# A change to a kernel

A Trainium2 kernel in raw Bass. Each change is traced through the code before it is run; then its result is given, and at the end why.

## The kernel

This version passes the check below. Parts that the changes do not touch are left out, as marked.

~~~python
from contextlib import ExitStack
import concourse.bass as bass
from concourse import mybir
ALU = mybir.AluOpType
ACT = mybir.ActivationFunctionType
AX = mybir.AxisListType.X
# ... lines 7 to 12 stand in the diff
KD = D // P
H, DH = 16, 16
N = B * T
GB = 4
# ... lines 17 to 20 left out
E0, E0S, E1 = 14, 2, 4
QW = 2 * T
# ... lines 23 to 28 stand in the diff
        return
    engine.wait_ge(sem, value)
# ... lines 31 to 37 left out
class Core:
    def __init__(self, nc, ctx):
# ... lines 40 to 46 stand in the diff
        self.g_x = self.sb("g_x", [P, 2], F32)
        self.g_f = self.sb("g_f", [P, 2], F32)
# ... lines 49 to 52 left out
        self.gate = self.sb("gate", [T, 2, B], F32)
        self.pos = self.sb("pos", [T, 2, B], mybir.dt.int32)
        self.rstd2 = self.sb("rstd2", [T, B], F32)
        self.ps = ctx.enter_context(nc.psum_tensor("ps", [P, 8, 512], F32))
    def sb(self, name, shape, dt, ctx=None):
        return (ctx or self.ctx).enter_context(self.nc.sbuf_tensor(name, shape, dt))
    def sem(self, name):
        self.sems.append(self.nc.alloc_semaphore(name=name))
        return self.sems[-1]
# ... lines 62 to 66 left out
def setup(nc, k, x, g_xattn, g_ffn):
    x_in, g_in, id_zero, id_done, tanh_done = (k.sem("setup_" + s) for s in
                                               ("x_in", "g_in", "id_zero", "id_done", "tanh"))
    with nc.Block() as block:
        @block.sync
        def _(sp):
            sp.dma_start(k.xs[:], x.rearrange("b t d -> t b d")).then_inc(x_in, 16)
# ... lines 74 to 77 left out
        def _(pool):
            nc.gpsimd.memset(k.ident[:], 0.0).then_inc(id_zero, 1)
            pool.wait_ge(id_zero, 1)
            nc.gpsimd.affine_select(out=k.ident[:], in_=k.ident[:], compare_op=ALU.not_equal, fill=1.0,
                                    base=0, pattern=[[-1, P]], channel_multiplier=1).then_inc(id_done, 1)
# ... lines 83 to 89 left out
def normalise(nc, k, name, rms=None, again=None):
    stats_done, var_done, root_done, rstd_done, xn_done, full, hi_done, lo_done, sq_done, sq_root, r_done, aux = (
        k.sem(f"{name}_{s}") for s in ("stats", "var", "root", "rstd", "xn", "full", "hi", "lo", "sq",
                                       "sqroot", "r", "aux"))
    with ExitStack() as ctx:
# ... lines 95 to 100 left out
        with nc.Block() as block:
            @block.vector
            def _(dve):
                nc.vector.memset(eps[:, 0:1], LN_EPS).then_inc(eps_set, 1)
                nc.vector.memset(eps[:, 1:2], RMS_EPS).then_inc(eps_set, 1)
                for b in range(B):
                    nc.vector.bn_stats(stats[:, b, :], k.xs[:, b, :]).then_inc(stats_done, 1)
# ... lines 108 to 138 left out
            def _(act):
# ... lines 140 to 142 left out
                if rms:
# ... lines 144 to 150 left out
                    nc.scalar.activation(rms[1][:], sums[:], ACT.Sqrt, bias=eps[:, 1:2],
                                         scale=1.0 / D).then_inc(sq_root, 1)
# ... lines 153 to 202 left out
        self.b, self.half, self.odd = b, half, odd
# ... lines 204 to 211 left out
def l0_attention(nc, k, ctxT, Wq, bq, Wk, bk, Wv, bv, Wo, bo, xd):
    with ExitStack() as ctx:
        sb = lambda name, shape, dt: k.sb("a0_" + name, shape, dt, ctx)
        sem = lambda name: k.sem("a0_" + name)
# ... lines 216 to 218 left out
        pair = sb("pair", [P, 2], F32)
# ... lines 220 to 227 left out
        with nc.Block() as block:
            @block.sync
            def _(sp):
# ... lines 231 to 233 left out
                for g in range(NG):
                    rows = slice(GB * g, GB * (g + 1))
                    sp.wait_ge(q_lo, (g + 1) * KD * 2)
                    for jj in range(JJ):
                        for a, part in ((0, 0), (1, 0), (2, 1)):
                            sp.dma_start(stkQ[32 * a:32 * a + 32, rows, :, jj, :],
                                         QS[32 * jj:32 * jj + 32, part, rows].rearrange("p b t h q -> p b t (h q)")).then_inc(q_in, 16)
                sp.wait_ge(q_in, NG * 3 * JJ * 16)
            @block.vector
            def _(dve):
                nc.vector.tensor_reduce(pair[:], k.ident[:].rearrange("p (h two d) -> p two h d", two=2, d=DH),
                                        mybir.AxisListType.XY, ALU.add).then_inc(pair_sum, 1)
                dve.wait_ge(pair_sum, 1)
                nc.vector.tensor_scalar(pair[:], pair[:], DH ** -0.5, None, ALU.mult).then_inc(pair_done, 1)
# ... lines 248 to 251 left out
                for g in range(NG):
                    rows = slice(GB * g, GB * (g + 1))
                    dve.wait_ge(q_copied, KD * (g + 1))
                    for t in range(KD):
                        q = qf[:, t, g * GT:(g + 1) * GT].rearrange("p (b q) -> p b q", q=T)
                        for h in range(2):
                            n = (g * KD + t) * 2 + h
                            nc.vector.tensor_scalar(QS[:, 0, rows, t, h, :], q, pair[:, h:h + 1], None, ALU.mult).then_inc(q_hi, 1)
                            dve.wait_ge(q_hi, n + 1)
                            nc.vector.scalar_tensor_tensor(QS[:, 1, rows, t, h, :], q, pair[:, h:h + 1],
                                                           QS[:, 0, rows, t, h, :], ALU.mult, ALU.subtract).then_inc(q_lo, 1)
# ... lines 263 to 295 left out
        mx = sb("mx", [T, 2, H], F32)
        cneg = sb("cneg", [HH, 2, 2, 2, T], BF16)
# ... lines 298 to 304 stand in the diff
        psMX = k.ps[:, 4:6, :]
        psPV = k.ps[:, 6, 0:T]
# ... lines 307 to 310 left out
        one_set, ones_in, v_ones, passed, zero_set = sem("oneset"), sem("onesin"), sem("vones"), sem("passed"), sem("zeroset")
        ctx_in = [sem(f"ctxin{i}") for i in range(2)]
        k_sp, k_pool = ([sem(f"kin{q}{i}") for i in range(4)] for q in ("sp", "pool"))
# ... lines 314 to 335 left out
        with nc.Block() as block:
            @block.sync
            def _(sp):
# ... lines 339 to 347 stand in the diff
                    sp.sem_inc(passed, 1)
                    sp.dma_start(ctxF[:, l.odd], ctxT[bass.ds(l.b, 1)].rearrange("b (t p) s -> p (b t) s", p=P))\
                        .then_inc(ctx_in[l.odd], 16)
                def place_maxima(n, half):
                    sp.wait_ge(turn_free, 2 * n.b + half + 1)
                    for part in range(2):
                        sp.dma_start(stkQ[96 + part:97 + part, bass.ds(n.b, 1), half].rearrange("o b j (h q) -> o (b j h) q", q=T),
# ... lines 355 to 456 left out
            def _(act):
                act.wait_ge(v_ones, 1)
                def emit(p, b, n, w, x, l):
                    for s in range(NJ):
                        row, g = (p, 2 + s // 2) if s < 4 else (b, s // 2 - 2)
                        if row is not None and s % 2 == 0:
                            act.wait_ge(pv_full, row.b * NH + g + 1)
                            nc.scalar.activation(oT[:], psPV, ACT.Copy).then_inc(o_copied, 1)
                        if w is not None and s % 2 == 0:
# ... lines 466 to 473 left out
                            else:
# ... lines 475 to 477 left out
                                nc.scalar.activation(V[:, w.slot, c0:c0 + nc_, :, 0:DH],
                                                     psP[:C, 0:nc_ * D].rearrange("p (c h d) -> p c h d", c=nc_, d=DH),
                                                     ACT.Copy).then_inc(v_free, 1)
# ... lines 481 to 484 left out
                        if s == 1:
                            for row in x:
                                act.wait_ge(ctx_in[row.odd], row.half * 16 + 16)
                                at_least(act, proj_full, row.b * TASKS - 2 * TASKS + TASKS)
                                nc.scalar.activation(ctxH[:, row.odd], ctxF[:, row.odd], ACT.Copy).then_inc(ctx_hi, 1)
                run(act, emit)
# ... lines 491 to 496 stand in the diff
                def emit(p, b, n, w, x, l):
# ... lines 498 to 509 left out
            def _(dve):
# ... lines 511 to 523 left out
                def finish(b, g):
# ... lines 525 to 527 left out
                    nc.vector.tensor_tensor(
                        attn[:, bass.ds(b.b, 1), g * QH * DH:(g + 1) * QH * DH].rearrange("p o (h d) -> p (o h) d", d=DH),
                        psO[:, :, 0:DH], rden[:, g % 2, :].unsqueeze(2).broadcast_to([T, QH, DH]), ALU.mult).then_inc(o_free, 1)
                def emit(p, b, n, w, x, l):
                    for s in range(NJ):
# ... lines 533 to 541 left out
                        if w is not None and s in (1, 3):
                            i = s // 2
                            dve.wait_ge(k_hi, w.b * KD + i + 1)
                            nc.vector.scalar_tensor_tensor(KS[:, w.odd, 1, i, :], psP[:, :S], bias[:, 1, i:i + 1],
                                                           KS[:, w.odd, 0, i, :], ALU.add, ALU.subtract).then_inc(k_free, 1)
                run(dve, emit)
        output_projection(nc, k, "a0", attn, bias[:, 2, :], wo, bo_b, ctx)
def output_projection(nc, k, name, attn, bv, wo, bo_b, ctx):
    aT = [k.sb(f"{name}_aT_{p}", [P, 2, KD, GT], BF16, ctx) for p in ("hi", "lo")]
    t_full, hi_done, lo_done, y_full, y_used, sum_done = (
# ... lines 552 to 606 left out
    def link(ins):
        count[0] += 1
        ins.then_inc(sem, 1)
        engine.wait_ge(sem, count[0])
# ... lines 611 to 620 left out
def route(nc, k, name, router_dram, E, gate, eps, factor, ctx, rms=None, affine=None):
    EP = max(E, 8)
    sb = lambda n_, shape, dt: k.sb(f"{name}_r_{n_}", shape, dt, ctx)
    sem = lambda n_: k.sem(f"{name}_r_{n_}")
# ... lines 625 to 627 left out
    iota_i, iota = sb("iotai", [T, EP], mybir.dt.int32), sb("iota", [T, EP], F32)
# ... lines 629 to 634 left out
        sem(s) for s in ("in", "iota", "parts", "sumsfull", "full", "expready", "exp", "step"))
    over = lambda ap: ap.unsqueeze(2).broadcast_to([T, B, EP])
    logits = k.ps[:T, 0, 0:B * E].rearrange("p (b e) -> p b e", e=E)
    with nc.Block() as block:
# ... lines 639 to 661 left out
        def _(dve):
# ... lines 663 to 667 left out
            if affine:
                scale, offset, rstd = affine
# ... lines 670 to 705 left out
            link(tt(red[:], m8[:, :, 0], m8[:, :, 1], ALU.add))
            link(ts(red[:], red[:], eps, None, ALU.add))
            link(nc.vector.reciprocal(red[:], red[:]))
            link(ts(red[:], red[:], factor, None, ALU.mult))
            for i in range(2):
                link(tt(pick[:, i], iota[:].unsqueeze(1).broadcast_to([T, B, EP]), over(idxf[:, :, i]), ALU.is_equal))
                link(tt(pick[:, i], pick[:, i], over(m8[:, :, i]), ALU.mult))
            link(tt(pick[:, 0], pick[:, 0], pick[:, 1], ALU.add))
            link(tt(gate[:, :, 0:E], pick[:, 0, :, 0:E], over_e(red[:]), ALU.mult))
SLOT_S = E0
class Load:
    def __init__(self, n, shared, e, slot):
        self.n, self.shared, self.e, self.slot = n, shared, e, slot
        self.scale = E0 + e if shared else e
# ... lines 720 to 723 left out
class Unit0:
    def __init__(self, u):
        self.u, self.odd = u, u % 2
        self.shared = u // SH if u < 2 * SH else None
        self.block = u - 2 * SH if self.shared is None else None
        self.part = u % SH if self.shared is not None else None
# ... lines 730 to 736 stand in the diff
        E = E0
        w1 = [sb(f"w1{p}", [P, E0 + 1, KD, HID], BF16) for p in ("hi", "lo")]
# ... lines 739 to 743 left out
        xg = sb("xg", [P, 3, D], F32)
# ... lines 745 to 748 left out
        yo = sb("yo", [P, 3, D], F32)
# ... lines 750 to 754 left out
        iota_i = sb("iotai", [T, 2 * E + NBLK], mybir.dt.int32)
        iota = sb("iota", [T, 2 * E + NBLK], F32)
        tri = sb("tri", [T, T], F32)
        trib = sb("trib", [T, 2, T], BF16)
        L, EX, tmp = (xg[:T, i, 0:B * E].rearrange("p (b e) -> p b e", e=E) for i in range(3))
        pick = sb("pick", [T, 2, B, E], F32)
        Mb = sb("Mb", [T, B + 1, E], BF16)
        top, gate = sb("top", [T, 2, B], F32), k.gate
        red, red2 = sb("red", [T, B], F32), sb("red2", [T, B], F32)
        cnt, nblk, incl, base = (sb(n_, [T, E], F32) for n_ in ("cnt", "nblk", "incl", "base"))
        cmp = yo[:T].rearrange("p i d -> p (i d)")
        ones_e = sb("ones", [T, E], F32)
        posf, pos = sb("posf", [T, 2, B], F32), k.pos
        bexf, bexp = sb("bexf", [1, NBLK], F32), sb("bexp", [1, NBLK], mybir.dt.int32)
        LOADS = l0_loads()
        units = [Unit0(u) for u in range(UNITS)]
# ... lines 771 to 777 stand in the diff
            sem(s) for s in ("rwin", "rin", "made", "tri", "w1hi", "w1lo", "w2hi", "w2lo", "epsset", "stats", "var", "root",
                             "step", "xndve", "xnact", "xfull", "xhi", "xlo", "rp", "logits", "expready", "exp", "mb",
                             "rank", "pos", "bexp", "scattered", "tfull", "thi", "tlo", "upfull", "act", "hhi", "hlo",
# ... lines 781 to 783 left out
        iota_e, iota_c, iota_b = iota[:, 0:E], iota[:, E:2 * E], iota[:, 2 * E:]
        logits = k.ps[:T, 6, 0:B * E].rearrange("p (b e) -> p b e", e=E)
        rank = k.ps[:T, 7, 0:(B + 1) * E].rearrange("p (b e) -> p b e", e=E)
        over_e = lambda ap: ap.unsqueeze(2).broadcast_to([T, B, E])
        RANK_AT = 3
        SCATTER_FROM, SCATTERS = 9, 5
        XG_AHEAD = 3
# ... lines 791 to 798 left out
        with nc.Block() as block:
            @block.sync
            def _(sp):
# ... lines 802 to 811 left out
                        sp.wait_ge(w2_lo, l.n - NRAW + 1)
                    sp.dma_start(raw2[:, i], s2[l.e].rearrange("(t p) n -> p t n", p=P)).then_inc(w_in2[i], 16)
# ... lines 814 to 830 stand in the diff
                nc.gpsimd.iota(iota_i[:, E:2 * E], pattern=[[P, E]], base=0, channel_multiplier=0).then_inc(made, 1)
                nc.gpsimd.iota(iota_i[:, 2 * E:], pattern=[[1, NBLK]], base=0, channel_multiplier=0).then_inc(made, 1)
                nc.gpsimd.memset(tri[:], 1.0).then_inc(tri_done, 1)
                pool.wait_ge(tri_done, 1)
                nc.gpsimd.affine_select(out=tri[:], in_=tri[:], compare_op=ALU.is_gt, fill=0.0, base=0,
                                        pattern=[[1, T]], channel_multiplier=-1).then_inc(tri_done, 1)
                def split2(l):
                    i = l.n % NRAW
                    pool.wait_ge(w_in2[i], 16 * (l.n // NRAW + 1))
                    pool.wait_ge(w2_hi, l.n + 1)
                    nc.gpsimd.tensor_tensor(w2[1][:, l.slot], raw2[:, i], w2[0][:, l.slot], ALU.subtract).then_inc(w2_lo, 1)
                for l in LOADS[:SCATTER_FROM]:
                    split2(l)
                pool.wait_ge(filled, 16)
                pool.wait_ge(pos_done, 1)
                pool.wait_ge(xn_act, B // 2)
# ... lines 847 to 860 stand in the diff
                    pe.wait_ge(xn_dve, (g + 1) * GB // 2)
# ... lines 862 to 865 left out
                    for i in range(GB):
                        for t in range(KD):
                            last = nc.tensor.transpose(k.ps[:, bank + t, i * T:(i + 1) * T],
                                                       k.xn[:, GB * g + i, t * P:(t + 1) * P], k.ident[:T, :T])
# ... lines 870 to 885 left out
                def turned(s):
                    b = s.block
                    pe.wait_ge(xg_in[b % 3], 16 * (b // 3 + 1))
                    at_least(pe, t_lo, b - 1)
                    for t in range(KD):
                        last = nc.tensor.transpose(k.ps[:, 6 + s.odd, t * P:(t + 1) * P], xg[:, b % 3, t * P:(t + 1) * P], k.ident[:])
                    last.then_inc(t_full, 1)
# ... lines 893 to 944 left out
            def _(act):
                act.wait_ge(var_done, B)
# ... lines 947 to 951 left out
                for b in range(0, B, 2):
                    nc.scalar.activation(k.xn[:, b, :], k.xs[:, b, :], ACT.Identity, bias=nmean[:, b:b + 1],
                                         scale=sc[:, b:b + 1]).then_inc(xn_act, 1)
                act.wait_ge(rw_in, 32)
                def split1(l):
# ... lines 957 to 960 left out
                    for t in range(KD):
                        nc.scalar.activation(w1[0][:, l.slot, t, :], raw1[:, i, t, :], ACT.Copy,
                                             scale=rw[:, l.scale, t:t + 1]).then_inc(w1_hi, 1)
                def high2(l):
                    i = l.n % NRAW
                    act.wait_ge(w_in2[i], 16 * (l.n // NRAW + 1))
                    nc.scalar.activation(w2[0][:, l.slot], raw2[:, i], ACT.Copy).then_inc(w2_hi, 1)
                split1(LOADS[0])
                high2(LOADS[0])
                for g in range(NG):
                    act.wait_ge(x_full, g + 1)
                    bank = 2 * (g % 2)
                    nc.scalar.activation(k.xT[0][:, :, cols(g)], k.ps[:, bank:bank + 2, :GT], ACT.Copy).then_inc(x_hi, 1)
# ... lines 974 to 978 left out
                def x_high(s):
                    act.wait_ge(t_full, s.block + 1)
                    at_least(act, up_full, s.u - 1)
                    nc.scalar.activation(xgT[0][:, s.odd], k.ps[:, 6 + s.odd, 0:KD * P].rearrange("p (t n) -> p t n", t=KD),
                                         ACT.Copy).then_inc(t_hi, 1)
                def silu(s):
# ... lines 985 to 988 left out
                    else:
                        nc.scalar.activation(hf[:].rearrange("p (o n) -> p o n", o=2), k.ps[:, 2 * s.odd:2 * s.odd + 2, 0:2 * QW],
# ... lines 991 to 999 stand in the diff
                        x_high(t)
# ... lines 1001 to 1012 left out
            def _(dve):
                link = linker(dve, step)
                tt, ts, stt = nc.vector.tensor_tensor, nc.vector.tensor_scalar, nc.vector.scalar_tensor_tensor
                nc.vector.memset(eps[:, 0:1], LN_EPS).then_inc(eps_set, 1)
                nc.vector.memset(eps[:, 1:2], RMS_EPS).then_inc(eps_set, 1)
                for b in range(B):
                    nc.vector.bn_stats(stats[:, b, :], k.xs[:, b, :]).then_inc(st_done, 1)
                for b in range(B):
                    dve.wait_ge(st_done, b + 1)
                    nc.vector.bn_aggr(k.mv[:, b, :], stats[:, b, :]).then_inc(var_done, 1)
                dve.wait_ge(made, 3)
                nc.vector.tensor_copy(iota[:], iota_i[:]).then_inc(made, 1)
# ... lines 1025 to 1032 left out
                dve.wait_ge(var_done, B)
# ... lines 1034 to 1039 left out
                stt(nmean[:], k.mv[:, :, 0], -1.0, sc[:], ALU.mult, ALU.mult).then_inc(norm_done, 1)
                for b in range(1, B, 2):
                    ts(k.xn[:, b, :], k.xs[:, b, :], k.mv[:, b, 0:1], sc[:, b:b + 1], ALU.subtract, ALU.mult).then_inc(xn_dve, 1)
# ... lines 1043 to 1057 left out
                def split2(l):
                    i = l.n % NRAW
                    dve.wait_ge(w_in2[i], 16 * (l.n // NRAW + 1))
                    dve.wait_ge(y_full, SH)
                    nc.vector.tensor_copy(w2[0][:, l.slot], raw2[:, i]).then_inc(last_hi, 1)
                    dve.wait_ge(last_hi, 1)
                    tt(w2[1][:, l.slot], raw2[:, i], w2[0][:, l.slot], ALU.subtract).then_inc(last_lo, 1)
                def choose():
# ... lines 1066 to 1070 left out
                    for i in range(2):
                        if i == 0:
                            link(ts(pick[:, 0], L, 0.0, None, ALU.is_equal))
                        else:
                            dve.wait_ge(exp_done, 1)
                            link(stt(L, pick[:, 0], -1e30, L, ALU.mult, ALU.add))
                            link(nc.vector.reduce_max(top[:, 1, :], L, AX))
                            link(tt(pick[:, 1], L, over_e(top[:, 1, :]), ALU.is_equal))
                        link(tt(tmp, pick[:, i], iota_e.unsqueeze(1).broadcast_to([T, B, E]), ALU.mult))
                        link(nc.vector.reduce_max(red[:], tmp, AX))
                        link(tt(pick[:, i], tmp, over_e(red[:]), ALU.is_equal))
                    tt(Mb[:, 0:B, :], pick[:, 0], pick[:, 1], ALU.add).then_inc(mb_done, 1)
                    link(tt(tmp, pick[:, 1], EX, ALU.mult))
                    link(nc.vector.reduce_sum(top[:, 1, :], tmp, AX))
                    link(nc.vector.reduce_sum(red[:], EX, AX))
                    link(stt(red[:], red[:], L0_GATE_EPS, top[:, 1, :], ALU.mult, ALU.add))
# ... lines 1087 to 1093 stand in the diff
                    grid = cmp[:, 0:E * E].rearrange("p (e j) -> p e j", j=E)
                    link(tt(grid, cnt[:].unsqueeze(2).broadcast_to([T, E, E]), iota_c.unsqueeze(1).broadcast_to([T, E, E]), ALU.is_gt))
                    link(nc.vector.reduce_sum(nblk[:], grid, AX))
                    link(nc.vector.tensor_tensor_scan(incl[:], ones_e[:], nblk[:], 0.0, ALU.mult, ALU.add))
                    link(tt(base[:], incl[:], nblk[:], ALU.subtract))
                    link(ts(base[:], base[:], float(P), None, ALU.mult))
                    link(tt(tmp, rank[:, 0:B, :], base[:].unsqueeze(1).broadcast_to([T, B, E]), ALU.add))
# ... lines 1101 to 1103 left out
                    nc.vector.tensor_copy(pos[:], posf[:]).then_inc(pos_done, 1)
                    of = cmp[0:1, 0:NBLK * E].rearrange("p (i e) -> p i e", e=E)
                    link(tt(of, iota_b[0:1].unsqueeze(2).broadcast_to([1, NBLK, E]),
                            incl[0:1].unsqueeze(1).broadcast_to([1, NBLK, E]), ALU.is_ge))
# ... lines 1108 to 1120 left out
                def add_shared(s):
                    dve.wait_ge(y_full, s.u + 1)
                    for q in range(2):
                        b = 2 * s.part + q
                        at_least(dve, ys_used, B * s.shared)
                        stt(k.xs[:, b, :], k.ps[:T, 4 + s.odd, q * D:(q + 1) * D], k.tg_f[:T, 0:1], k.xs[:, b, :],
                            ALU.mult, ALU.add).then_inc(ys_used, 1)
# ... lines 1128 to 1130 left out
                for s in range(-2, UNITS):
# ... lines 1132 to 1140 left out
                    if s == SH - 1:
                        split2(LOADS[-1])
# ... lines 1143 to 1147 left out
class Ready:
    def __init__(self, nc, k, ctx):
        sb = lambda name, shape, dt: k.sb("f1_" + name, shape, dt, ctx)
        self.w1 = [sb(f"w1{p}", [P, E1, KD, HID], BF16) for p in ("hi", "lo")]
        self.w2 = [sb(f"w2{p}", [P, E1, HM, D], BF16) for p in ("hi", "lo")]
        self.ln = sb("ln", [P, 2, E1, HM], F32)
# ... lines 1154 to 1160 stand in the diff
        NP = B // 2
        SCALE = D ** -0.5
# ... lines 1163 to 1170 left out
        W = [sb(f"W{p}", [P, KD, D + 1], BF16) for p in ("hi", "lo")]
        wcol = sb("wcol", [P, KD], F32)
# ... lines 1173 to 1179 stand in the diff
        mv3 = sb("mv3", [T, B, 2], F32)
        rstd3 = sb("rstd3", [T, B], F32)
# ... lines 1182 to 1201 left out
        r_in, vec_in, rt_done, rp_done, off_full, off_done, w_hi, w_lo, log_full, log_done, on_done = (
            sem(s) for s in ("rin", "vecin", "rtdone", "rpdone", "offfull", "offdone", "whi", "wlo", "logfull", "logdone", "ondone"))
# ... lines 1204 to 1223 stand in the diff
        batch = lambda b: 0 <= b < B
        pair = lambda p: 0 <= p < NP
        cols = lambda p: slice(2 * p * T, 2 * (p + 1) * T)
        two = lambda p: slice(2 * p, 2 * p + 2)
        in_pair = lambda b: slice((b % 2) * T, (b % 2 + 1) * T)
        ps_pair = lambda bank: k.ps[:, bank, 0:KD * 2 * T].rearrange("p (t q) -> p t q", t=KD)
        with nc.Block() as block:
            @block.sync
            def _(sp):
# ... lines 1233 to 1241 left out
                for b in range(B):
                    load(b)
                    if b == 2:
# ... lines 1245 to 1247 left out
                        for i, n in enumerate(("ln_g", "ln_b")):
                            sp.dma_start(f1.ln[:, i], a["F1_" + n]).then_inc(vec_in, 16)
                        for i, n in enumerate(("on_g", "on_b")):
                            sp.dma_start(f1.on[:, i, :], a["F1_" + n].partition_broadcast(T)).then_inc(vec_in, 16)
                    if 3 <= b < 3 + E1:
                        e = b - 3
                        sp.dma_start(raw1[:, e], a["F1_w1"][e].rearrange("(t p) n -> p t n", p=P)).then_inc(e_in[e], 16)
                        sp.dma_start(raw2[:, e], a["F1_w2"][e].rearrange("(t p) n -> p t n", p=P)).then_inc(e_in[e], 16)
# ... lines 1256 to 1273 stand in the diff
                        nc.gpsimd.tensor_tensor(k.rstd[:, two(p)], v2[:, two(p)], half[:], ALU.pow).then_inc(rstd_done, 1)
                    if i % 2 == 0 and pair((i - 2) // 2):
                        p = (i - 2) // 2
                        pool.wait_ge(v3_ready, p + 1)
                        nc.gpsimd.tensor_tensor(rstd3[:, two(p)], v3[:, two(p)], half[:], ALU.pow).then_inc(rstd3_done, 1)
                    b = i + 2
                    if batch(b):
# ... lines 1281 to 1283 left out
                        nc.gpsimd.tensor_tensor(k.xs[:, b, :], k.xs[:, b, :], cb[:], ALU.add).then_inc(cb_done, 1)
# ... lines 1285 to 1288 left out
                    if 0 <= n < 2 * E1:
                        pool.wait_ge(w_hi, n + 1)
                        if n % 2 == 0:
                            nc.gpsimd.tensor_tensor(f1.w1[1][:, n // 2], raw1[:, n // 2], f1.w1[0][:, n // 2], ALU.subtract).then_inc(w_lo, 1)
                        else:
                            nc.gpsimd.tensor_tensor(f1.w2[1][:, n // 2], raw2[:, n // 2], f1.w2[0][:, n // 2], ALU.subtract).then_inc(w_lo, 1)
                pool.wait_ge(w_lo, 2 * E1)
                pool.wait_ge(r2_ready, 1)
                nc.gpsimd.tensor_tensor(k.rstd2[:], v3[:], half[:, 0:1].broadcast_to([T, B]), ALU.pow).then_inc(r2_done, 1)
                pool.wait_ge(r2_done, 1)
            @block.tensor
            def _(pe):
# ... lines 1301 to 1326 left out
                def scores(b):
                    if b == 0:
                        pe.wait_ge(split_lo, 1)
                    pe.wait_ge(qk_lo, KD * (b // 2 + 1))
# ... lines 1331 to 1421 left out
            def _(act):
# ... lines 1423 to 1427 left out
                def normed(b, rstd, nm, ready, done):
                    act.wait_ge(ready, b // 2 + 1)
                    nc.scalar.activation(k.xn[:, b, :], k.xs[:, b, :], ACT.Identity, bias=nm[:, b:b + 1],
                                         scale=rstd[:, b:b + 1]).then_inc(done, 1)
# ... lines 1432 to 1449 left out
                for i in range(FIRST, LAST):
# ... lines 1451 to 1475 left out
                    if batch(i):
# ... lines 1477 to 1479 left out
                        nc.scalar.activation(pT[:, b % 2], k.ps[:C, PT, 0:SC * T].rearrange("p (c q) -> p c q", c=SC),
                                             ACT.Copy).then_inc(pt_copied, 1)
# ... lines 1482 to 1494 left out
                    if 0 <= n < 2 * E1:
                        act.wait_ge(e_in[n // 2], 32)
                        if n % 2 == 0:
                            nc.scalar.activation(f1.w1[0][:, n // 2], raw1[:, n // 2], ACT.Copy).then_inc(w_hi, 1)
                        else:
                            nc.scalar.activation(f1.w2[0][:, n // 2], raw2[:, n // 2], ACT.Copy).then_inc(w_hi, 1)
            @block.vector
            def _(dve):
                tt, ts, stt = nc.vector.tensor_tensor, nc.vector.tensor_scalar, nc.vector.scalar_tensor_tensor
                dve.wait_ge(b_in, 48)
                nc.vector.tensor_copy(wide[:, 0], bias[:, 0, :].unsqueeze(2).broadcast_to([P, KD, T])).then_inc(wide_set, 1)
                nc.vector.tensor_copy(wide[:, 1], bias[:, 2, :].unsqueeze(2).broadcast_to([P, KD, T])).then_inc(wide_set, 1)
                def weights():
# ... lines 1508 to 1512 left out
                    stt(A[1][:], k.ps[:, ST, :].rearrange("p (t n) -> p t n", t=KD), -SCALE, A[0][:],
                        ALU.mult, ALU.subtract).then_inc(split_lo, 1)
                    dve.wait_ge(split_hi, 2)
                    stt(V[1][:], k.ps[:, PT, :].rearrange("p (t n) -> p t n", t=KD), k.tg_x[:, 1:2], V[0][:],
# ... lines 1517 to 1522 left out
                    tt(cb[:], k.ps[:T, Y1, :D], bo_b[:], ALU.add).then_inc(wide_set, 1)
# ... lines 1524 to 1534 stand in the diff
                    if b % 2 == 1:
                        p = b // 2
                        dve.wait_ge(var_done, b + 1)
                        ts(v2[:, two(p)], k.mv[:, two(p), 1], LN_EPS, None, ALU.add).then_inc(v_ready, 1)
# ... lines 1539 to 1551 left out
                for i in range(FIRST, LAST):
                    if batch(i):
                        b = i
                        dve.wait_ge(s_full, b + 1)
                        nc.vector.tensor_reduce(low[:, b:b + 1], k.ps[:T, ST, :S], AX, ALU.min).then_inc(low_done, 1)
                        dve.wait_ge(low_done, b + 1)
                        dve.wait_ge(qbk_done, b + 1)
                        ts(shift[:, b:b + 1], low[:, b:b + 1], qbk[:, b:b + 1], qbk[:, b:b + 1], ALU.add, ALU.subtract).then_inc(shift_done, 1)
                    if batch(i - 1):
                        b = i - 1
                        dve.wait_ge(mt_hi, b + 1)
                        tt(mT[1][:, b % 2], k.ps[:, MT, 0:KD * T].rearrange("p (t q) -> p t q", t=KD), mT[0][:, b % 2],
                           ALU.subtract).then_inc(mt_lo, 1)
                    if i == 6:
                        dve.wait_ge(off_full, 1)
                        dve.wait_ge(log_full, 1)
                        nc.vector.tensor_copy(f1.offset[:], k.ps[:T, X3, 0:E1]).then_inc(off_done, 1)
                    if i % 2 == 1 and pair((i + 1) // 2):
                        p = (i + 1) // 2
                        for m in range(KD):
                            dve.wait_ge(qk_hi, KD * (p + 1))
                            stt(qkT[1][:, p % 2, m, :], k.ps[:, QK, m * 2 * T:(m + 1) * 2 * T], bqk[:, m:m + 1], qkT[0][:, p % 2, m, :],
                                ALU.add, ALU.subtract).then_inc(qk_lo, 1)
                    if i % 2 == 1 and pair((i + 3) // 2):
                        p = (i + 3) // 2
                        dve.wait_ge(rstd_done, p + 1)
                        stt(nm2[:, two(p)], k.mv[:, two(p), 0], -1.0, k.rstd[:, two(p)], ALU.mult, ALU.mult).then_inc(nm_done, 1)
                    if i % 2 == 1 and pair((i - 3) // 2):
                        p = (i - 3) // 2
                        dve.wait_ge(rstd3_done, p + 1)
                        stt(nm3[:, two(p)], mv3[:, two(p), 0], -1.0, rstd3[:, two(p)], ALU.mult, ALU.mult).then_inc(nm3_done, 1)
                    if batch(i + 1):
# ... lines 1584 to 1586 left out
                        stt(k.xs[:, b, :], k.ps[:T, Y2, :D], k.tg_x[:T, 1:2], k.xs[:, b, :], ALU.mult, ALU.add).then_inc(y2_used, 1)
# ... lines 1588 to 1623 left out
def l1_experts(nc, k, a, f1):
    with ExitStack() as ctx:
        sb = lambda name, shape, dt: k.sb("f1_" + name, shape, dt, ctx)
        sem = lambda name: k.sem("f1_" + name)
        gate = sb("gate", [T, B, E1], F32)
        w1, w2, ln, on = f1.w1, f1.w2, f1.ln, f1.on
        L, EX, tmp, first, second = (sb(n, [T, B, E1], F32) for n in ("L", "EX", "tmp", "first", "second"))
        order = sb("order", [T, E1], F32)
# ... lines 1632 to 1663 left out
        with nc.Block() as block:
# ... lines 1665 to 1687 left out
            def _(act):
                act.wait_ge(eps_set, 1)
                def emit(s, t, m):
# ... lines 1691 to 1700 left out
                    if s is not None:
                        act.wait_ge(shift_done, s.n + 1)
                        at_least(act, t_full, s.n - 1)
                        nc.scalar.activation(z[:, s.odd, :], k.ps[:T, s.odd, :], ACT.Identity, bias=shift[:, s.odd:s.odd + 1],
                                             scale=rstd[:, s.odd:s.odd + 1]).then_inc(z_done, 1)
# ... lines 1706 to 1718 left out
            def _(dve):
# ... lines 1720 to 1750 left out
                def choose():
                    link = linker(dve, step)
                    tt, ts, stt = nc.vector.tensor_tensor, nc.vector.tensor_scalar, nc.vector.scalar_tensor_tensor
# ... lines 1754 to 1779 left out
        a_done, v_done, sq_done, r_done, n_done, g_done, add_done, x_done, stored = (
            sem(s) for s in ("ostat", "ovar", "osq", "or", "on1", "on2", "on3", "ox", "stored"))
        with nc.Block() as block:
            @block.vector
            def _(dve):
# ... lines 1785 to 1795 left out
                for g in range(NG):
                    r = slice(GB * g, GB * (g + 1))
                    wide = lambda i: on[:, i, :].unsqueeze(1).broadcast_to([T, GB, D])
                    dve.wait_ge(n_done, GB * (g + 1))
                    nc.vector.tensor_tensor(acc[:, r, :], acc[:, r, :], wide(0), ALU.mult).then_inc(g_done, 1)
                    nc.vector.tensor_tensor(k.xs[:, r, :], k.xs[:, r, :], wide(1), ALU.add).then_inc(add_done, 1)
                    dve.wait_ge(g_done, g + 1)
                    dve.wait_ge(add_done, g + 1)
                    nc.vector.tensor_tensor(k.xs[:, r, :], k.xs[:, r, :], acc[:, r, :], ALU.add).then_inc(x_done, 1)
# ... lines 1805 to 1809 left out
            def _(sp):
                for g in range(NG):
                    sp.wait_ge(x_done, g + 1)
                    sp.dma_start(a["out"][GB * g:GB * (g + 1)].rearrange("b t d -> t b d"),
                                 k.xs[:, GB * g:GB * (g + 1), :]).then_inc(stored, 16)
                sp.wait_ge(stored, 16 * NG)
def store(nc, k, out):
    stored = k.sem("stored")
    with nc.Block() as block:
        @block.sync
        def _(sp):
            sp.dma_start(out.rearrange("b t d -> t b d"), k.xs[:]).then_inc(stored, 16)
            sp.wait_ge(stored, 16)
def build(nc, a, out, stages=4):
    a = dict(a, out=out)
    with ExitStack() as ctx:
# ... lines 1826 to 1842 stand in the diff
        else:
            store(nc, k, out)
# ... lines 1845 to 1882 left out
~~~

## The check

Each version is built for the chip and then run in the instruction-level simulator with its race detector on. The run must end, and the outputs must be finite and agree with the reference within bounds. A version can fail by a data race, a semaphore race, a deadlock, NaN or inf, wrong values, a read of memory that it has not written, or a refusal by the build. The simulator fills memory that was never written with NaN and refuses most reads of bytes that still belong to an earlier tile.

## Change 1, to the kernel above

~~~diff
--- before.py
+++ after.py
@@ -7,6 +7,7 @@
 F32 = mybir.dt.float32
 BF16 = mybir.dt.bfloat16
 U32 = mybir.dt.uint32
+I32 = mybir.dt.int32
 P = 128
 B, T, D = 16, 112, 256
 S, SC, C = 375, 3, 125
@@ -23,6 +24,7 @@
 LN_EPS = 1e-5
 RMS_EPS = 1.1920929e-07
 L0_GATE_EPS, L1_GATE_EPS = 1e-9, 1e-8
+ROW = D + 2
 NBLK = (2 * N - E0 - (2 * N - E0) % P) // P + E0
 def at_least(engine, sem, value):
     if isinstance(value, int) and value <= 0:
@@ -40,7 +42,8 @@
         self.nc, self.ctx = nc, ctx
         self.sems = []
         self.xs = self.sb("xs", [T, B, D], F32)
-        self.xn = self.sb("xn", [T, B, D], F32)
+        self.xn_row = self.sb("xn", [T, B, ROW], F32)
+        self.xn = self.xn_row[:, :, 0:D]
         self.xT = [self.sb(f"xT_{p}", [P, KD, N], BF16) for p in ("hi", "lo")]
         self.ident = self.sb("ident", [P, P], F32)
         self.filled = nc.alloc_semaphore(name="filled")
@@ -298,7 +301,7 @@
         oT = sb("oT", [P, T], F32)
         rden = sb("rden", [T, 2, QH], F32)
         attn = k.xn
-        zero = sb("zero", [P, D], F32)
+        zero = sb("zero", [P, ROW], F32)
         ONES = 200
         one = sb("one", [4 * KD * JJ * S // ONES, ONES], BF16)
         psST = k.ps[:, 0:4, :].rearrange("p (u b) (two n) -> p u (b two) n", u=2, two=2)
@@ -339,9 +342,9 @@
                 sp.wait_ge(one_set, 1)
                 for r in range(2):
                     sp.dma_start(stkK[96 + r:97 + r].rearrange("o a t j s -> o (a t j s)"), one[:]).then_inc(ones_in, 16)
-                sp.wait_ge(zero_set, 1)
+                sp.wait_ge(zero_set, 2)
                 sp.dma_start(xd.rearrange("(n p) d -> p n d", p=P),
-                             zero[:].unsqueeze(1).broadcast_to([P, NBLK, D])).then_inc(k.filled, 16)
+                             zero[:].unsqueeze(1).broadcast_to([P, NBLK, ROW])).then_inc(k.filled, 16)
                 def load(l):
                     if not isinstance(l.b, int) or l.b >= 2:
                         sp.wait_ge(ctx_lo, l.b - 1)
@@ -491,6 +494,8 @@
             @block.gpsimd
             def _(pool):
                 nc.gpsimd.memset(zero[:], 0.0).then_inc(zero_set, 1)
+                pool.wait_ge(zero_set, 1)
+                nc.gpsimd.iota(zero[:, D:D + 1].bitcast(I32), pattern=[[0, 1]], base=2 * N, channel_multiplier=1).then_inc(zero_set, 1)
                 nc.gpsimd.memset(V[:], 0.0).then_inc(v_zero, 1)
                 pool.wait_ge(v_zero, 1)
                 nc.gpsimd.memset(V[:, :, :, :, DH], 1.0).then_inc(v_ones, 1)
@@ -730,7 +735,7 @@
         self.width = P if self.shared is None else QW
 SH = B // 2
 UNITS = 2 * SH + NBLK
-def l0_experts(nc, k, a, xd, yd, filled):
+def l0_experts(nc, k, a, xd, ya, filled):
     with ExitStack() as ctx:
         sb = lambda name, shape, dt: k.sb("f0_" + name, shape, dt, ctx)
         sem = lambda name: k.sem("f0_" + name)
@@ -771,7 +776,9 @@
         w_in1 = [sem(f"win1{i}") for i in range(NRAW)]
         w_in2 = [sem(f"win2{i}") for i in range(NRAW)]
         xg_in = [sem(f"xgin{i}") for i in range(3)]
-        y_st = [sem(f"yst{i}") for i in range(3)]
+        ig = sb("ig", [P, NBLK, 2], F32)
+        ig_in, gate_set, rows_set = sem("igin"), sem("gateset"), sem("rowsset")
+        y_put = [sem(f"yput{i}") for i in range(3)]
         (rw_in, r_in, made, tri_done, w1_hi, w1_lo, w2_hi, w2_lo, eps_set, st_done, var_done, root_done, step, xn_dve,
          xn_act, x_full, x_hi, x_lo, rp_done, logits_done, exp_ready, exp_done, mb_done, rank_done, pos_done, bexp_done,
          scattered, t_full, t_hi, t_lo, up_full, act_done, h_hi, h_lo, y_full, y_out, ys_used, rms_done, ms_done, norm_done) = (
@@ -814,17 +821,12 @@
                 for l in LOADS:
                     load(l)
                 sp.wait_ge(scattered, 16 * 2 * B)
-                for b in range(NBLK + XG_AHEAD):
-                    if b < NBLK:
-                        if b >= 3:
-                            sp.wait_ge(t_full, b - 2)
-                        sp.dma_start(xg[:, b % 3, :], xd[b * P:(b + 1) * P, :]).then_inc(xg_in[b % 3], 16)
-                    d = b - XG_AHEAD
-                    if d >= 0:
-                        sp.wait_ge(y_out, d + 1)
-                        sp.dma_start(yd[d * P:(d + 1) * P, :], yo[:, d % 3, :]).then_inc(y_st[d % 3], 16)
-                for i in range(3):
-                    sp.wait_ge(y_st[i], 16 * len(range(i, NBLK, 3)))
+                for b in range(NBLK):
+                    if b >= 3:
+                        sp.wait_ge(t_full, b - 2)
+                    sp.dma_start(xg[:, b % 3, :], xd[b * P:(b + 1) * P, 0:D]).then_inc(xg_in[b % 3], 16)
+                    if b == 1:
+                        sp.dma_start(ig[:], xd.rearrange("(n p) d -> p n d", p=P)[:, :, D:ROW]).then_inc(ig_in, 16)
             @block.gpsimd
             def _(pool):
                 nc.gpsimd.iota(iota_i[:, 0:E], pattern=[[-1, E]], base=E, channel_multiplier=0).then_inc(made, 1)
@@ -847,14 +849,30 @@
                 ahead = list(LOADS[SCATTER_FROM:-1])
                 for n in range(2 * B):
                     i, b = n // B, n % B
+                    if b == 0:
+                        if i == 0:
+                            pool.wait_ge(gate_set, 1)
+                        else:
+                            split2(ahead.pop(0))
+                            pool.wait_ge(scattered, 16 * B)
+                        nc.gpsimd.iota(k.xn_row[:, :, D].bitcast(I32), pattern=[[T, B]], base=i * N, channel_multiplier=1).then_inc(rows_set, 1)
+                        nc.gpsimd.tensor_copy(k.xn_row[:, :, D + 1], gate[:, i, :]).then_inc(rows_set, 1)
+                        pool.wait_ge(rows_set, 2 * i + 2)
                     nc.gpsimd.indirect_dma_start(
                         out=xd, out_offset=bass.IndirectOffsetOnAxis(pos[:, i, b:b + 1], 0),
-                        in_=k.xn[:, b, :], in_offset=None, bounds_check=NBLK * P - 1, oob_is_err=True).then_inc(scattered, 16)
+                        in_=k.xn_row[:, b, :], in_offset=None, bounds_check=NBLK * P - 1, oob_is_err=True).then_inc(scattered, 16)
                     if n % SCATTERS == SCATTERS - 1 and ahead:
                         split2(ahead.pop(0))
                 for l in ahead:
                     split2(l)
-                pool.wait_ge(scattered, 16 * 2 * B)
+                pool.wait_ge(ig_in, 16)
+                for b in range(NBLK):
+                    pool.wait_ge(y_out, b + 1)
+                    nc.gpsimd.indirect_dma_start(
+                        out=ya, out_offset=bass.IndirectOffsetOnAxis(ig[:, b, 0:1].bitcast(I32), 0), in_=yo[:, b % 3, :],
+                        in_offset=None, bounds_check=2 * N + P - 1, oob_is_err=True).then_inc(y_put[b % 3], 16)
+                for i in range(3):
+                    pool.wait_ge(y_put[i], 16 * len(range(i, NBLK, 3)))
             @block.tensor
             def _(pe):
                 for g in range(NG):
@@ -991,9 +1009,12 @@
                                              ACT.Silu).then_inc(act_done, 1)
                 def out(s):
                     act.wait_ge(y_full, s.u + 1)
+                    if s.block == 0:
+                        act.wait_ge(ig_in, 16)
                     if s.block >= 3:
-                        act.wait_ge(y_st[s.block % 3], 16 * (s.block // 3))
-                    nc.scalar.activation(yo[:, s.block % 3, :], k.ps[:, 4 + s.odd, 0:D], ACT.Copy).then_inc(y_out, 1)
+                        act.wait_ge(y_put[s.block % 3], 16 * (s.block // 3))
+                    nc.scalar.activation(yo[:, s.block % 3, :], k.ps[:, 4 + s.odd, 0:D], ACT.Copy,
+                                         scale=ig[:, s.block, 1:2]).then_inc(y_out, 1)
                 for s in range(-2, UNITS):
                     t, m, d = block_of(s + 2), unit_of(s + 1), unit_of(s)
                     if t is not None:
@@ -1087,7 +1108,7 @@
                     link(ts(red[:], red[:], 1.0, None, ALU.add))
                     link(nc.vector.reciprocal(red[:], red[:]))
                     link(ts(gate[:, 0, :], red[:], k.tg_f[:T, 0:1], None, ALU.mult))
-                    link(tt(gate[:, 1, :], gate[:, 0, :], top[:, 1, :], ALU.mult))
+                    tt(gate[:, 1, :], gate[:, 0, :], top[:, 1, :], ALU.mult).then_inc(gate_set, 1)
                 def place():
                     dve.wait_ge(rank_done, 1)
                     link(nc.vector.tensor_copy(cnt[:], rank[:, B, :]))
@@ -1154,7 +1175,7 @@
         self.on = sb("on", [T, 2, D], F32)
         self.offset = sb("offset", [T, E1], F32)
         self.logits = sb("logits", [T, B, E1], F32)
-def l1_attention(nc, k, a, yd, f1):
+def l1_attention(nc, k, a, ya, f1):
     with ExitStack() as ctx:
         sb = lambda name, shape, dt: k.sb("a1_" + name, shape, dt, ctx)
         sem = lambda name: k.sem("a1_" + name)
@@ -1173,7 +1194,6 @@
         bqk = sb("bqk", [P, KD], F32)
         c0 = sb("c0", [T, 1], F32)
         half = sb("half", [T, 2], F32)
-        yg = sb("yg", [T, 2, B, D], F32)
         stats = sb("stats", [T, B, 6], F32)
         stats3 = sb("stats3", [T, B, 6], F32)
         v2, v3 = sb("v2", [T, B], F32), sb("v3", [T, B], F32)
@@ -1204,20 +1224,20 @@
         SPLIT_FROM, LOW_FROM = 4, 6
         w_in, b_in, bo_in = sem("win"), sem("bin"), sem("boin")
         wv_in = sem("wvin")
-        yg_in = [sem(f"ygin{b}") for b in range(B)]
+        y_in = [[sem(f"yin{i}{p}") for p in range(NP)] for i in range(2)]
         cT_in = [sem(f"ctin{i}") for i in range(CT)]
         cR_in = [sem(f"crin{i}") for i in range(CR)]
         (wide_set, prod_full, split_hi, split_lo, small_set, half_set,
          s_full, m_full, qk_full, y2_full, pt_full, y1_full, x_full, x3_full,
          exp_done, mt_hi, qk_hi, pt_copied, xn_done, xn3_done, xt_hi, xt3_hi, ctx_hi, qbk_done,
-         low_done, shift_done, mt_lo, y2_used, qk_lo, add_done, st_done, var_done, v_ready, nm_done, xt_lo, xt3_lo,
+         low_done, shift_done, mt_lo, y2_used, qk_lo, st_done, var_done, v_ready, nm_done, xt_lo, xt3_lo,
          rden_done, y1_used, st3_done, var3_done, v3_ready, nm3_done,
          rstd_done, cb_done, ctx_lo, rstd3_done, r2_ready, r2_step, r2_done) = (
             sem(s) for s in (
                 "wideset", "prodfull", "splithi", "splitlo", "smallset", "halfset",
                 "sfull", "mfull", "qkfull", "y2full", "ptfull", "y1full", "xfull", "x3full",
                 "expdone", "mthi", "qkhi", "ptcopied", "xndone", "xn3done", "xthi", "xt3hi", "ctxhi", "qbkdone",
-                "lowdone", "shiftdone", "mtlo", "y2used", "qklo", "adddone", "stdone", "vardone", "vready", "nmdone", "xtlo", "xt3lo",
+                "lowdone", "shiftdone", "mtlo", "y2used", "qklo", "stdone", "vardone", "vready", "nmdone", "xtlo", "xt3lo",
                 "rdendone", "y1used", "st3done", "var3done", "v3ready", "nm3done",
                 "rstddone", "cbdone", "ctxlo", "rstd3done", "r2ready", "r2step", "r2done"))
         FIRST, LAST = -6, B + 6
@@ -1256,18 +1276,22 @@
                 sp.wait_ge(vec_in, 64)
             @block.gpsimd
             def _(pool):
-                def gather(b):
-                    for i in range(2):
-                        nc.gpsimd.indirect_dma_start(
-                            out=yg[:, i, b, :], out_offset=None, in_=yd,
-                            in_offset=bass.IndirectOffsetOnAxis(k.pos[:, i, b:b + 1], 0),
-                            bounds_check=NBLK * P - 1, oob_is_err=True).then_inc(yg_in[b], 16)
-                gather(0)
+                def rows(p, i):
+                    if i == 1:
+                        pool.wait_ge(y_in[0][p], 16)
+                    pool.dma_start(k.xs[:, two(p)], ya[i * N + 2 * p * T:i * N + 2 * (p + 1) * T].rearrange("(b t) d -> t b d", t=T),
+                                   accum_op=ALU.add).then_inc(y_in[i][p], 16)
+                for p in range(3):
+                    rows(p, 0)
+                for p in range(3):
+                    rows(p, 1)
                 nc.gpsimd.memset(half[:], -0.5).then_inc(half_set, 1)
                 pool.wait_ge(half_set, 1)
                 for i in range(FIRST, LAST):
-                    if batch(i + 7):
-                        gather(i + 7)
+                    if i % 2 == 0 and pair((i + 10) // 2) and i >= -4:
+                        rows((i + 10) // 2, 0)
+                    if i % 2 == 1 and pair((i + 9) // 2) and i >= -3:
+                        rows((i + 9) // 2, 1)
                     if i % 2 == 0 and pair((i + 4) // 2):
                         p = (i + 4) // 2
                         pool.wait_ge(v_ready, p + 1)
@@ -1524,11 +1548,7 @@
                     dve.wait_ge(wide_set, 3)
                     ts(cb[:], cb[:], k.tg_x[:T, 1:2], None, ALU.mult).then_inc(small_set, 1)
                 def front(b):
-                    dve.wait_ge(yg_in[b], 32)
-                    stt(k.xs[:, b, :], yg[:, 0, b, :], k.gate[:, 0, b:b + 1], k.xs[:, b, :], ALU.mult, ALU.add).then_inc(add_done, 1)
-                    dve.wait_ge(add_done, 2 * b + 1)
-                    stt(k.xs[:, b, :], yg[:, 1, b, :], k.gate[:, 1, b:b + 1], k.xs[:, b, :], ALU.mult, ALU.add).then_inc(add_done, 1)
-                    dve.wait_ge(add_done, 2 * b + 2)
+                    dve.wait_ge(y_in[1][b // 2], 16)
                     nc.vector.bn_stats(stats[:, b, :], k.xs[:, b, :]).then_inc(st_done, 1)
                     dve.wait_ge(st_done, b + 1)
                     nc.vector.bn_aggr(k.mv[:, b, :], stats[:, b, :]).then_inc(var_done, 1)
@@ -1826,17 +1846,17 @@
         k = Core(nc, ctx)
         setup(nc, k, a["x"], a["g_xattn"], a["g_ffn"])
         normalise(nc, k, "n0")
-        xd = nc.dram_tensor("f0_xd", (NBLK * P, D), F32, kind="Internal").ap()
-        yd = nc.dram_tensor("f0_yd", (NBLK * P, D), F32, kind="Internal").ap()
+        xd = nc.dram_tensor("f0_xd", (NBLK * P, ROW), F32, kind="Internal").ap()
+        ya = nc.dram_tensor("f0_ya", (2 * N + P, D), F32, kind="Internal").ap()
         l0_attention(nc, k, a["ctxT"], a["L0_Wq"], a["L0_bq"], a["L0_Wk"], a["L0_bk"], a["L0_Wv"], a["L0_bv"],
                      a["L0_Wo"], a["L0_bo"], xd)
         k.release()
         if stages >= 2:
-            l0_experts(nc, k, a, xd, yd, k.filled)
+            l0_experts(nc, k, a, xd, ya, k.filled)
             k.release()
         if stages >= 3:
             f1 = Ready(nc, k, ctx)
-            l1_attention(nc, k, a, yd, f1)
+            l1_attention(nc, k, a, ya, f1)
             k.release()
         if stages >= 4:
             l1_experts(nc, k, a, f1)
~~~

### Trace

1. Hunks in order.
- I32 and ROW = 258 are added.
- `xn` becomes columns 0:256 of `xn_row` [112,16,258].
- `zero` widens to 258, gets an index in column 256, and `zero_set` counts to 2.
- `xd` rows widen to 258.
- `l0_experts` takes `ya`, and gains `ig`, `ig_in`, `gate_set`, `rows_set` and `y_put`.
- SP drops the `yd` stores and loads `ig`.
- Pool writes columns D and D+1 of `xn_row`, scatters 258-wide rows, then scatters `yo` into `ya`.
- ACT scales by `ig`.
- The last gate product increments `gate_set` instead of the link.
- `l1_attention` drops `yg`, `yg_in` and `add_done`; Pool adds `ya` into `k.xs` by accumulating DMA.
- `build` makes `xd` (NBLK*P, 258) and `ya` (2N+P, 256).

2. Constants. N = 1792 and 2N = 3584. 3570 % 128 = 114, so NBLK = 27 + 14 = 41. `xd` has 5248 rows and `ya` has 3712. Bound 2N+P-1 = 3711 is the last row.

3. The zero source. The Pool memset brings `zero_set` to 1, `pool.wait_ge(zero_set, 1)` precedes the iota over column 256, and the iota brings it to 2. SP waits for 2. Partition p holds integer 3584+p and gate 0.0. With "(n p) d -> p n d", row n*128+p gets index 3584+p. The bytes travel as fp32 copies without a cast, so the integers survive.

4. Columns of `xn_row`. For i=0, Pool has passed `pos_done` and then `gate_set` ≥ 1. gate[:,0] was linked before gate[:,1] was issued, so both are complete. Iota writes 0 + 112*b + t and `tensor_copy` writes the gate; `rows_set` reaches 2 and the wait is for 2*0+2. For i=1 the wait `scattered` ≥ 256 covers all 16 earlier reads of the row, and `rows_set` then reaches 4, as awaited. Can PE still be transposing `k.xn`? Its reads are columns 0:256, and the gates depend on logits built from those transposes. Disjoint and ordered.

5. Does removing the link leave a stale read? The linker counts its own calls, so later values stay consistent. gate[:,1] has no other printed reader than Pool. The `top` read by that product is not rewritten in the printed lines of `place`.

6. Can `split2(ahead.pop(0))` at n=16 find an empty list, or block? The body of `l0_loads` is left out; 14 routed and 2 shared loads would give 16, so `ahead` would hold 6. Pops at n=4, 9, 14 leave 3. With n=16, 19 and 24 it empties; the later pops are guarded. Those six splits preceded the last scatter before the change too (n=4,...,29), so ACT owes no new `w2_hi` before scatter completion.

7. SP issues xg 0 and 1 and then `ig` without a `t_full` wait. At b=3 it waits `t_full` ≥ 1, supplied by PE from block 0. `ig` is read after `scattered` ≥ 512, and Pool had waited for `filled`, so every byte of `xd` is written. Runs of 2 elements number 5248, or 328 per engine, far under the 65,535 descriptor limit.

8. ACT waits `ig_in` at block 0, before its first `ig` read. A [P,1] fp32 scale on Copy has the form of `rw[:, l.scale, t:t + 1]` in `split1`. Block 3 waits `y_put[0]` ≥ 16, and block 40 waits `y_put[1]` ≥ 208, after 13 earlier scatters on that slot (1, 4, ..., 37). Only one is in flight per semaphore. Final waits are 16*14, 16*14 and 16*13. No slot of `yo` is overwritten while read.

9. Destination rows. A real row goes to i*1792 + 112*b + t once. A padding row at partition p goes to 3584+p. Within one scatter the indices are unique. Across scatters, can two unordered ones name the same row? Block b is ordered behind b-3 only. Trailing unused blocks are wholly padding, so blocks b, b+1 and b+2 can all write 3584..3711 unordered. The Trainium skill (DMA page) says that two DMAs through the same engine are not ordered. Every such value is a finite product times gate 0.0, and rows from 3584 up are never read: `rows` ends at 2*1792. No result depends on the order. Whether the detector resolves the rows of an indirect destination is not shown; the passing kernel's 32 scatters into `xd`, each with `out=xd` and no wait between, show it does not treat them as whole-tensor conflicts. This stays open as a possible race.

10. Layer 1 accumulation. `rows(0..2, 0)` and then `rows(0..2, 1)` are issued up front, and the second waits `y_in[0][p]` ≥ 16. The skill's rule that an accumulate must wait for the earlier access of its bytes is met. At i=-4, 0, 4 the first half issues pairs 3, 5, 7; at i=-3, 1, 5 the second half issues them; -2 and 2 give 4 and 6, and so on. All eight pairs are covered. The shapes are [112,2,256] on both sides. Accumulation from Pool is the allowed path.

11. Does Pool issue late enough to deadlock DVE? Pair p's second half is issued at i = 2p-9; the old gathers for that pair came at 2p-7 and 2p-6. Pool's `v_ready` wait at i=2 is for pair 3, issued at -3. Each is earlier than before, so no cycle appears. `front` waits `y_in[1][b//2]`, and Pool issued that only after `y_in[0]`; the DVE statistics therefore see both sums. ACT's `normed` follows through `nm_done`.

12. Values. The gate already carries `tg_f`, and scaling before storage equals scaling at the add. All 3584 real rows of `ya` are written before Pool's last `y_put` wait.

13. Space. `ig` adds 328 bytes and `xn_row` 128 per partition in the expert stage, while `yg` frees 32 KiB in the next. The expert total cannot be formed, since NRAW and several shapes are left out. The merge "p o (h d) -> p (o h) d" has o of count 1, so its stride of 258 does not matter.

14. Weighing. Semaphores, shapes, indices and values all close. The riskiest access is the padding write into `ya` from neighbouring blocks: it carries equal zeros to unread rows, and only a detector that follows runtime rows would object. Ordinary access to `yo` closes with `act.wait_ge(y_put[s.block % 3], ...)`. A pass is somewhat more likely than a reported race.

Verdict before the run: it passes the check (chance of passing: 60 in 100).

### Result

The version failed with a data race.

~~~text
RaceCondition: Single-core race (core 0)
WRITE(f0_ya) without proper synchronization with prior op WRITE(f0_ya) that updates f0_yput1 to 16, but this WRITE only waited on f0_yput1 >= 0 since its last clear or decrement (4 increments before that are not counted). Both are SDMA packets (numbered per (queue, engine) ring, over the whole run, in the order their producers registered them): prior is packet #129 on SWDGE queue 0 (qPoolDynamic) engine 7; current is packet #131 on SWDGE queue 0 (qPoolDynamic) engine 7: same ring (engine 7), but no packet from #129 up to (not including) #131 carries DMB or WB, and a bit on the later packet its [cut]
Prior Instruction I-6166 :  PL DMACopy out=[dt.float32@f0_ya_set:[[256, 3712], [1, 256]]] in=[dt.float32@f0_yo_set+256:[[768, 128], [1, 256]], dt.int32@f0_ig_set+2:[[82, 128], [1, 1]], R[Pool_val_3711_6164]] queue=qPoolDynamic mode=Copy oob_is_err=True cce_op=AluOpType.bypass single_packet=False ant_dge_precooked=False  update:S[f0_yput1]+=16
Current Instruction I-6174 :  PL DMACopy out=[dt.float32@f0_ya_set:[[256, 3712], [1, 256]]] in=[dt.float32@f0_yo_set:[[768, 128], [1, 256]], dt.int32@f0_ig_set+6:[[82, 128], [1, 1]], R[Pool_val_3711_6172]] queue=qPoolDynamic mode=Copy oob_is_err=True cce_op=AluOpType.bypass single_packet=False ant_dge_precooked=False  update:S[f0_yput0]+=16
~~~

## Trying a fix

Step 9 found it. I-6166 is block 1 (`ig` offset 2, `y_put[1]`) and I-6174 block 3 (offset 6, `y_put[0]`); both can write rows from 3584 up. Block 3 waits only for block 0. Every scatter into `ya` must follow its predecessor's full count.

~~~diff
--- before.py
+++ after.py
@@ -868,4 +868,5 @@
                 pool.wait_ge(ig_in, 16)
                 for b in range(NBLK):
+                    at_least(pool, y_put[(b + 2) % 3], 16 * ((b + 2) // 3))
                     pool.wait_ge(y_out, b + 1)
                     nc.gpsimd.indirect_dma_start(
~~~

Block 1 waits `y_put[0]` ≥ 16, block 3 `y_put[2]` ≥ 16, block 4 `y_put[0]` ≥ 32; block 0 waits for nothing. Each awaited increment was issued by Pool one block earlier, so no cycle arises, and the chain orders all 41 scatters. No space or semaphore is added. The remaining risk is a second fault in the accumulating DMAs of layer 1, whose later accesses partly lie in left-out lines. Chance of passing: 84 in 100.

The patched version passed the check.

The pass confirms that scatters into `ya` lacked an order. With the new wait, each of the 41 scatters starts after its predecessor has landed. That is more order than needed: the cause's "Every scatter into `ya` must follow its predecessor's full count" is too strong. Real rows are written once, so only the shared padding rows need the order. Giving each block's padding its own rows at the `zero` fill, with `ya` and the scatter's `bounds_check` enlarged to match, would remove the overlap without it. Given up is the overlap of scatters in flight. The patched version was not run on a chip.

## Why change 1 failed

The check asks for an order between the writes of two DMA copies unless their bytes are disjoint. The Trainium skill's DMA page says what gives one: neither one ring nor the set of engines orders two writes, and the completion semaphore does.

Before the change, block b was stored to its own rows of `yd`, `b * P` to `(b + 1) * P`, so unordered stores never met. Real rows of `ya` keep that property; padding rows lost it when one index per partition was broadcast to all blocks.

On a chip the order would not matter: the rows are plain writes of zero-gated values, and layer 1 reads only rows below 3584.

The trace in hindsight. Steps 9 and 14 went wrong. Step 9 found the shared rows and the missing order, then left it: "Whether the detector resolves the rows of an indirect destination is not shown". Its next clause pointed the other way. The passing kernel's 32 scatters into `xd` have no wait between them and different rows. If the detector lets them pass by resolving rows, it will report equal rows.

Step 14 said "Semaphores, shapes, indices and values all close", but no semaphore ordered the pair. It then leaned on "equal zeros to unread rows", while the check names a data race as a failure whatever the values.

Step 9 named the overlap only for trailing unused blocks, which is true of them but incomplete. A partly filled tail block of any expert has padding too, which is how early blocks can meet. Following block 3 through `act.wait_ge(y_put[s.block % 3], 16 * (s.block // 3))` shows what is awaited, and `pool.wait_ge(y_out, b + 1)` adds no scatter to it. The patched version adds the wait on the scatter just before. Steps 2 and 8 hold.

To carry over. When a scatter sends padding slots to dummy rows, check that no two scatters in flight together share a dummy row. Unread rows and equal values do not stop a race report.
